# A change to a kernel

A Trainium2 kernel in raw Bass. Each change is traced through the code before it is run; then its result is given, and at the end why.

## The inputs

The reference program's inputs, by name, type and shape:

~~~text
x: float32 [8, 112, 512]
ctx_2048: float32 [8, 375, 512]
L0_xattn_q_w: float32 [512, 512]
L0_xattn_q_b: float32 [512]
L0_xattn_k_w: float32 [512, 512]
L0_xattn_k_b: float32 [512]
L0_xattn_v_w: float32 [512, 512]
L0_xattn_v_b: float32 [512]
L0_xattn_k_img_w: float32 [512, 512]
L0_xattn_k_img_b: float32 [512]
L0_xattn_v_img_w: float32 [512, 512]
L0_xattn_v_img_b: float32 [512]
L0_xattn_o_w: float32 [512, 512]
L0_xattn_o_b: float32 [512]
L0_xattn_norm_q_w: float32 [512]
L0_xattn_norm_k_w: float32 [512]
L0_xattn_norm_k_img_w: float32 [512]
L0_ffn_W1: float32 [8, 512, 1024]
L0_ffn_b1: float32 [8, 1024]
L0_ffn_W2: float32 [8, 1024, 1024]
L0_ffn_b2: float32 [8, 1024]
L0_ffn_W3: float32 [8, 1024, 512]
L0_ffn_b3: float32 [8, 512]
L0_ffn_Wg: float32 [512, 8]
L0_ffn_bg: float32 [8]
~~~

## The kernel

This version passes the check below. Parts that the changes do not touch are left out, as marked.

~~~python
from contextlib import ExitStack
import concourse.bass as bass
from concourse import mybir
F32 = mybir.dt.float32
F32R = mybir.dt.float32r
U32 = mybir.dt.uint32
I32 = mybir.dt.int32
ALU = mybir.AluOpType
ACT = mybir.ActivationFunctionType
AX = mybir.AxisListType
P = 128
B, L, D = 8, 112, 512
NC = D // P
NH, HD = 16, 32
IMG, KEYS = 257, 375
TXT = KEYS - IMG
IMGE = IMG + 1
KT = 3
TAIL = KEYS - 2 * P
TOK = L + KEYS
E, H = 8, 1024
T = B * L
BLOCK = 256
MAX_BLOCKS = (2 * T - E) // BLOCK + E
PIECE = 2048
PIECES = 8
LN_EPS, RMS_EPS = 1e-5, 1e-6
WQ, WKI, WK, WVI, WV, WO = range(6)
V_QB, V_KB, V_KIB, V_VB, V_VIB, V_NQ, V_NK, V_NKI = range(8)
SLOT = {n: i for i, n in enumerate(("k0", "k1", "xT", "k2", "o", "q", "k3", "v0", "ms", "v1", "rb", "v2"))}
FILL = {0: [("k0", 0, 4)], 1: [("k0", 4, 8), ("k1", 0, 2)], 2: [("k1", 2, 8)], 3: [("xT", 0, 1), ("k2", 0, 4)],
        4: [("o", 0, 2)], 5: [("o", 2, 4)], 6: [("k2", 4, 8), ("q", 0, 4)], 7: [("q", 4, 13)],
        8: [("q", 13, 16), ("k3", 0, 2)], 9: [("k3", 2, 8)], 10: [("v0", 0, 2)], 11: [("v0", 2, 4)],
        12: [("ms", 0, 1), ("v1", 0, 2)], 13: [("v1", 2, 4)], 14: [("rb", 0, 1), ("v2", 0, 2)], 15: [("v2", 2, 4)]}
GROUPS = {"k": 8, "x": 1, "q": 16, "o": 4, "v": 4, "m": 1, "r": 1}
STAGE_AT = {h: [n for n, lo, hi in f if hi == GROUPS[n[0]]] for h, f in FILL.items()}
CHUNKS = [range(0, 4), range(4, 8)] + [range(8 + 2 * i, 10 + 2 * i) for i in range(4)]
KEYS_REST = 15
LAG = 2
FIRST, LAST, DONE = 0, B - 1, B
def tile_use(name, b):
    i = SLOT[name]
    short = i - (i > SLOT["o"])
    if isinstance(b, int) and b <= FIRST:
        g = (b + 1) * (len(SLOT) - 1) + short
        return g % 3, g // 3
    if isinstance(b, int) and b >= LAST:
        g = 12 * LAST + 10 + (b - LAST)
        return g % 3, g // 3
    return (10 + i) % 3, 4 * b + (10 + i) // 3
AFTER = 12 * LAST + 12
ROWS = (MAX_BLOCKS + 1) * BLOCK // P
ZERO_STORES = 2 * -(-ROWS // B)
def cross_attention_moe(nc, x, ctxT, ctx_last, wT, vecs, o_b, wg, bg, experts, b12, b3, out):
    with ExitStack() as ctx:
        def sb(name, shape, dt=F32):
            return ctx.enter_context(nc.sbuf_tensor(name, shape, dt))
        def psum(name, shape):
            return ctx.enter_context(nc.psum_tensor(name, shape, F32))
        def sem(name):
            return ctx.enter_context(nc.semaphore(name))
        slots_d = nc.dram_tensor("slots_d", ((MAX_BLOCKS + 1) * BLOCK, D), F32).ap()
        y_d = nc.dram_tensor("y_d", (MAX_BLOCKS * BLOCK, D), F32).ap()
        x1_d = nc.dram_tensor("x1_d", (B, L, D), F32).ap()
        vlast_d = nc.dram_tensor("vlast_d", (B, D), F32).ap()
# ... lines 66 to 68 left out
        xn2 = sb("xn2", [P, B, D])
        xb, xn, xr, x1 = sb("xb", [P, D]), sb("xn", [P, D]), sb("xr", [P, D]), sb("x1", [P, D])
        xs2 = sb("xs2", [P, 2, NC, L], F32R)
        qn = sb("qn", [P, 2, NC, L])
# ... lines 73 to 80 left out
        pidx, lneps, mhalf = sb("pidx", [P, 1]), sb("lneps", [P, 1]), sb("mhalf", [P, 4])
        st1, mv1, ve1, rs1 = sb("st1", [P, 6]), sb("mv1", [P, 2]), sb("ve1", [P, 1]), sb("rs1", [P, 1])
        st2, mv2, ve2, rs2 = sb("st2", [P, 6]), sb("mv2", [P, 2]), sb("ve2", [P, 1]), sb("rs2", [P, 1])
        msb, rr = sb("msb", [P, 4]), sb("rr", [P, 4])
        nmax, sums, rsum = sb("nmax", [P, 4, 2]), sb("sums", [P, 4, 2]), sb("rsum", [P, 4, 2])
        xlT = sb("xlT", [P, NC, B])
        xl2 = sb("xl2", [P, 2, NC, B], F32R)
        vlast = x1[0:B, :]
        off = [0]
        def part(n):
            off[0] += n
            return scr[:, off[0] - n:off[0]]
# ... lines 93 to 132 left out
        EH = [w2[:, i * PIECE:(i + 1) * PIECE] for i in range(4)]
        EL = [w2[:, (4 + i) * PIECE:(5 + i) * PIECE] for i in range(4)]
# ... lines 135 to 147 left out
        S = {n: sem(n) for n in (
            "vec_in", "small_in", "aggr", "rows_done", "held", "experts_over", "wh_done", "wl_done", "xl_in", "xlh", "xll", "consts", "zeroed", "zero_stored",
            "vbias_done", "nq_done", "vlast_mm", "vlast_sb", "vlast_out",
            "x_in", "c_in", "ch_done", "cl_done", "xr_in", "xr_ob", "ln1_stats", "ln1_mv", "ln1_var", "ln1_rstd", "xn_done",
            "ln2_stats", "ln2_mv", "ln2_var", "ln2_rstd", "xn2_done", "xh_done", "xl_done",
            "squares", "sum_a", "sum_b", "r_done", "diag_done", "q_done", "k_done", "qz_done",
# ... lines 154 to 165 left out
        def taken(eng, name, b):
            bank, cnt = tile_use(name, b)
            eng.wait_ge(tile_free[bank], cnt + 1)
        block = ctx.enter_context(nc.Block())
        def bodies(eng, body):
            body(-1, 1)
            body(FIRST, 0)
            with eng.Fori(0, (B - 2) // 2) as i:
                body(2 * i + 1, 1)
                body(2 * i + 2, 0)
            body(LAST, 1)
            body(DONE, 0)
        fixed = lambda b, v: isinstance(b, int) and b == v
        has_prep = lambda b: not (fixed(b, LAST) or fixed(b, DONE))
        has_tail = lambda b: not (fixed(b, -1) or fixed(b, FIRST))
        has_heads = lambda b: not (fixed(b, -1) or fixed(b, DONE))
        def split_ctx(act, n):
            act.wait_ge(S["c_in"], 16 * n)
            act.activation(cH, cr, ACT.Copy).then_inc(S["ch_done"], 1)
        @block.sync
        def _(sp):
            sp.dma_start(vec[:, :, :], vecs).then_inc(S["vec_in"], 16)
            order = (WKI, WK, WQ, WVI, WV, WO)
            for i, m in enumerate(order):
                if i >= 2:
                    sp.wait_ge(S["wh_done"], i - 1)
                    sp.wait_ge(S["wl_done"], i - 1)
                sp.dma_start(raw_w[i % 2], wT[m]).then_inc(wraw_in[i % 2], 16)
                if i == 1:
                    sp.dma_start(cr, ctxT[0]).then_inc(S["c_in"], 16)
                    sp.dma_start(xb[0:L, :], x[0]).then_inc(S["x_in"], 16)
                    sp.dma_start(xlT[:, :, :], ctx_last).then_inc(S["xl_in"], 16)
            sp.wait_ge(S["zeroed"], 1)
            zero = xn2[:, :, :].rearrange("p b d -> p (b d)")
            for dst in (slots_d, y_d):
                rows = dst.shape[0] // P
                flat = dst.rearrange("(p r) d -> p (r d)", r=rows)
                for r in range(0, rows, B):
                    n = min(B, rows - r) * D
                    sp.dma_start(flat[:, r * D:r * D + n], zero[:, 0:n]).then_inc(S["zero_stored"], 16)
            sp.wait_ge(S["vlast_sb"], 1)
            sp.dma_start(vlast_d, vlast).then_inc(S["vlast_out"], 16)
            sp.wait_ge(S["vlast_out"], 16)
            def body(b, p):
                if has_prep(b):
                    if not isinstance(b, int) or b < LAST - 1:
                        sp.wait_ge(S["ch_done"], b + 2)
                        sp.wait_ge(S["cl_done"], b + 2)
                        sp.dma_start(cr, ctxT[bass.ds(b + 2, 1)].rearrange("a p c k -> (a p) c k")).then_inc(S["c_in"], 16)
                        sp.wait_ge(S["xn_done"], b + 2)
                        sp.dma_start(xb[0:L, :], x[bass.ds(b + 2, 1)].rearrange("a p d -> (a p) d")).then_inc(S["x_in"], 16)
                if has_tail(b):
                    taken(sp, "o", b)
                    sp.dma_start(x1_d[bass.ds(b - 1, 1)].rearrange("a p d -> (a p) d"), x1[0:L, :]).then_inc(S["x1_stored"], 16)
                if has_heads(b):
                    sp.dma_start(xr[0:L, :], x[bass.ds(b, 1)].rearrange("a p d -> (a p) d")).then_inc(S["xr_in"], 16)
                if has_prep(b):
                    taken(sp, "v2", b)
                    sp.dma_start(vn[0:1, 1 - p, KT - 1, :], vlast_d[bass.ds(b + 1, 1), :]).then_inc(S["vrow_in"], 16)
            body(-1, 1)
            body(FIRST, 0)
            with sp.Fori(0, (B - 2) // 2 - 1) as i:
                body(2 * i + 1, 1)
                body(2 * i + 2, 0)
            body(LAST - 2, 1)
            body(LAST - 1, 0)
            body(LAST, 1)
            body(DONE, 0)
            sp.wait_ge(S["scattered"], 16 * 2 * B)
# ... lines 235 to 237 left out
            for pc in range(PIECES):
                if pc >= 4:
                    sp.wait_ge(S["eh_done"], pc - 3)
                    sp.wait_ge(S["el_done"], pc - 3)
                sp.dma_start(raw[pc % 4], experts[bass.ds(e0, 1), pc].rearrange("a p n -> (a p) n")).then_inc(raw_in[pc % 4], 16)
            used = sp.value_load(ebi[0:1, MAX_BLOCKS + 1:MAX_BLOCKS + 2], min_val=1, max_val=MAX_BLOCKS)
            with sp.Fori(0, MAX_BLOCKS) as j:
                with sp.If(j < used):
                    e = sp.value_load(ebi[0:1, bass.ds(j + 1, 1)], min_val=0, max_val=E - 1)
                    sp.wait_ge(S["xT_ready"], j + 1)
                    sp.dma_start(xs, slots_d[bass.ds((j + 1) * BLOCK, BLOCK), :].rearrange("(t p) d -> p t d", p=P)).then_inc(S["xs_in"], 16)
                    for pc in range(PIECES):
                        sp.wait_ge(S["eh_done"], PIECES * j + pc + 5)
                        sp.wait_ge(S["el_done"], PIECES * j + pc + 5)
                        sp.dma_start(raw[pc % 4], experts[bass.ds(e, 1), pc].rearrange("a p n -> (a p) n")).then_inc(raw_in[pc % 4], 16)
                    sp.wait_ge(S["y_sb"], j + 1)
                    sp.dma_start(y_d[bass.ds(j * BLOCK, BLOCK), :].rearrange("(t p) d -> p t d", p=P), ys).then_inc(S["y_out"], 16)
                    sp.wait_ge(S["y_out"], 16 * (j + 1))
                    sp.sem_inc(S["held"], 1)
# ... lines 257 to 278 left out
        def _(pool):
# ... lines 280 to 287 left out
            pool.dma_start(bgr[:, :], bg.rearrange("(a d) -> a d", a=1).partition_broadcast(P)).then_inc(S["small_in"], 16)
            pool.dma_start(b12s[:, :, :], b12).then_inc(S["small_in"], 16)
            pool.memset(rs1[:, :], 0.0).then_inc(S["consts"], 1)
            pool.wait_ge(S["consts"], 1)
            def rstd(b_count, mv, ve, rs, tag):
                pool.wait_ge(S[tag + "_mv"], b_count)
                pool.tensor_tensor(ve[0:L, :], mv[0:L, 1:2], lneps[0:L, :], ALU.add).then_inc(S[tag + "_var"], 1)
                pool.wait_ge(S[tag + "_var"], b_count)
                pool.tensor_tensor(rs[0:L, :], ve[0:L, :], mhalf[0:L, 0:1], ALU.pow).then_inc(S[tag + "_rstd"], 1)
            def head_queries(b, p, c):
                pool.wait_ge(S["q_done"], b + 1)
                if not (fixed(b, 0) and c < 2):
                    pool.wait_ge(S["s_ready"], NH * b + 4 * (c - 1))
                pool.tensor_tensor(qz[:, c % 2, :, :], qn[:, p, c:c + 1, :].to_broadcast([P, 4, L]),
                                   rows_of[:, :].unsqueeze(2).to_broadcast([P, 4, L]), ALU.mult).then_inc(S["qz_done"], 1)
            def body(b, p):
                if has_heads(b):
                    head_queries(b, p, 1)
                if has_prep(b):
                    rstd(b + 2, mv1, ve1, rs1, "ln1")
                if has_heads(b):
                    if fixed(b, FIRST):
                        pool.wait_ge(S["small_in"], 64)
                    pool.wait_ge(S["xr_in"], 16 * (b + 1))
                    pool.tensor_tensor(xr[0:L, :], xr[0:L, :], obr[0:L, :], ALU.add).then_inc(S["xr_ob"], 1)
                    head_queries(b, p, 2)
                if has_tail(b):
                    rstd(b, mv2, ve2, rs2, "ln2")
                if has_heads(b):
                    head_queries(b, p, 3)
                if has_prep(b):
                    n = b + 1
                    pool.wait_ge(S["squares"], n + 1)
                    pool.tensor_tensor(sq[:, 0:2, :], sq[:, 0:2, :], sq[:, 2:4, :], ALU.add).then_inc(S["sum_a"], 1)
                    pool.wait_ge(S["sum_a"], n + 1)
                    pool.tensor_tensor(sq[:, 0, :], sq[:, 0, :], sq[:, 1, :], ALU.add).then_inc(S["sum_b"], 1)
                    taken(pool, "ms", b)
                    pool.tensor_tensor(rr[:, :], msb[:, :], mhalf[:, :], ALU.pow).then_inc(S["r_done"], 1)
                    pool.wait_ge(S["r_done"], n + 1)
                    if fixed(b, -1):
                        pool.wait_ge(S["nq_done"], 3)
                    pool.tensor_tensor(diag.rearrange("p (t n) -> p t n", t=4), ident[:, :].unsqueeze(1).to_broadcast([P, 4, P]),
                                       rr[:, :].unsqueeze(2).to_broadcast([P, 4, P]), ALU.mult).then_inc(S["diag_done"], 1)
                    head_queries(b + 1, 1 - p, 0)
# ... lines 332 to 334 left out
            for c in range(2):
                for b in range(B):
                    pool.indirect_dma_start(
                        out=slots_d, out_offset=bass.IndirectOffsetOnAxis(ap=slotu[0:L, c, b:b + 1], axis=0),
                        in_=xn2[0:L, b, :], in_offset=None).then_inc(S["scattered"], 16)
            pool.wait_ge(S["experts_over"], 1)
            for b in range(B):
                if b >= 4:
                    pool.wait_ge(S["fin_b"], b - 3)
                for c in range(2):
                    pool.indirect_dma_start(
                        out=fin[b % 4][1 + c][0:L, :], out_offset=None, in_=y_d,
                        in_offset=bass.IndirectOffsetOnAxis(ap=slotu[0:L, c, b:b + 1], axis=0)).then_inc(fin_in[b % 4], 16)
        @block.scalar
        def _(act):
            for i, m in enumerate((WKI, WK, WQ, WVI, WV, WO)):
                act.wait_ge(wraw_in[i % 2], 16 * (i // 2 + 1))
                act.activation(wH(m), raw_w[i % 2], ACT.Copy).then_inc(S["wh_done"], 1)
                if i == 1:
                    split_ctx(act, 1)
                    act.wait_ge(S["xl_in"], 16)
                    act.activation(xl2[:, 0, :, :], xlT[:, :, :], ACT.Copy).then_inc(S["xlh"], 1)
            def stage(name, b, p):
                n = b + 1
                if name == "o":
                    return
                bank, cnt = tile_use(name, b)
                if name == "xT":
                    act.wait_ge(tile_ready[bank], cnt + 1)
                    act.activation(xs2[:, 0, :, :], tiles[:, bank, 0:NC * L].rearrange("p (c q) -> p c q", c=NC),
                                   ACT.Copy).then_inc(S["xh_done"], 1)
                if name in ("v0", "v1", "v2"):
                    t = int(name[1])
                    rows = P if t < 2 else TAIL
                    act.wait_ge(tile_ready[bank], cnt + 1)
                    act.activation(vn[0:rows, 1 - p, t, :], tiles[0:rows, bank, :], ACT.Copy).then_inc(tile_free[bank], 1)
                if name == "k3":
                    taken(act, "k3", b)
                    act.activation(sq[:, :, L:TOK], kn[:, 1 - p, :, :], ACT.Square)
                    act.activation(sq[:, :, 0:L], qn[:, 1 - p, :, :], ACT.Square).then_inc(S["squares"], 1)
            def weigh(b, p, h):
                s = h % 4
                act.wait_ge(S["max_done"], NH * b + h + 1)
                act.activation(probs[0:L, s, 0:IMG], scores[0:L, h % 2, 0:IMG], ACT.Exp,
                               bias=nmax[0:L, s, 0:1], accum_out=sums[0:L, s, 0:1])
                act.activation(probs[0:L, s, IMG:KEYS], scores[0:L, h % 2, IMG:KEYS], ACT.Exp,
                               bias=nmax[0:L, s, 1:2], accum_out=sums[0:L, s, 1:2]).then_inc(S["exp_done"], 1)
            def take_transposed(b, h):
                act.wait_ge(S["t_ready"], NH * b + h + 1)
                if not (fixed(b, 0) and h < 8):
                    act.wait_ge(S["pv_ready"], NC * b + h // 4 - 1)
                act.activation(probT[:, h % 8, :, :], ptb[:, h % 2, 0:KT * L].rearrange("p (t q) -> p t q", t=KT),
                               ACT.Copy).then_inc(S["pt_done"], 1)
            def take_attended(b, g):
                act.wait_ge(S["pv_ready"], NC * b + g + 1)
                act.activation(a2[:, 0, g, :], pvb[:, 0:L], ACT.Identity, bias=vbias[:, g:g + 1]).then_inc(S["ah_done"], 1)
            def body(b, p):
                for h in range(NH):
                    if has_heads(b):
                        weigh(b, p, h)
                    if h < LAG:
                        if has_tail(b):
                            take_transposed(b - 1, NH - LAG + h)
                    elif has_heads(b):
                        take_transposed(b, h - LAG)
                    if h == 2 and has_tail(b):
                        take_attended(b - 1, 3)
                    if h in (6, 10, 14) and has_heads(b):
                        take_attended(b, (h - 6) // 4)
                    if h == 0 and has_prep(b) and not fixed(b, -1):
                        split_ctx(act, b + 2)
                    for name in STAGE_AT[h]:
                        if has_prep(b):
                            stage(name, b, p)
                    if fixed(b, -1) and h == 15:
                        act.wait_ge(S["vlast_mm"], 1)
                        act.activation(vlast, pvb[0:B, :], ACT.Copy).then_inc(S["vlast_sb"], 1)
                        act.wait_ge(S["vbias_done"], 1)
            bodies(act, body)
            for b in range(B):
                g = AFTER + b
                act.wait_ge(tile_ready[g % 3], g // 3 + 1)
# ... lines 417 to 424 left out
            def convert(use, slot):
                act.wait_ge(raw_in[slot], 16 * (use + 1))
                act.activation(EH[slot], raw[slot], ACT.Copy).then_inc(S["eh_done"], 1)
            def split_input(j):
                act.wait_ge(S["xT_ready"], j + 1)
                act.activation(xTH, xTb[:, :, :].rearrange("p b (c n) -> p (b c) n", n=BLOCK), ACT.Copy).then_inc(S["xTh_done"], 1)
# ... lines 431 to 436 left out
            with act.Fori(0, MAX_BLOCKS) as j:
                with act.If(j < used):
                    e = act.value_load(ebi[0:1, bass.ds(j, 1)], min_val=0, max_val=E - 1)
                    for pc in range(PIECES):
                        if pc < 6:
                            for m in CHUNKS[pc]:
                                act.wait_ge(S["hid_ready"], 16 * j + m + 1)
                                act.wait_ge(S["hl_done"], 16 * j + m + 1)
                                act.activation(gel[:, m % 4, :], hid[m % 4][:, 0:BLOCK], ACT.Gelu,
                                               bias=b12s[:, bass.ds(e, 1), m:m + 1].rearrange("p a o -> p (a o)")
                                               ).then_inc(S["gel_done"], 1)
                        if pc < 6:
                            act.wait_ge(S["hid_ready"], 16 * j + CHUNKS[pc][-1] + 1)
                        else:
                            act.wait_ge(S["y_piece"], 2 * j + pc - 5)
                        convert(2 * j + pc // 4 + 1, pc % 4)
# ... lines 453 to 455 left out
        def _(dve):
# ... lines 457 to 465 left out
            dve.tensor_tensor(vbias[:, :], vec[:, V_VB, :], vec[:, V_VIB, :], ALU.add).then_inc(S["vbias_done"], 1)
            def split_ctx_low(n):
                dve.wait_ge(S["ch_done"], n)
                dve.tensor_tensor(cL, cr, cH.bitcast(F32), ALU.subtract).then_inc(S["cl_done"], 1)
            def ln_stats(count, src, st, mv, tag):
                dve.bn_stats(st[0:L, :], src[0:L, :]).then_inc(S[tag + "_stats"], 1)
                dve.wait_ge(S[tag + "_stats"], count)
                dve.sem_inc(S["aggr"], 1)
                dve.bn_aggr(mv[0:L, :], st[0:L, :]).then_inc(S[tag + "_mv"], 1)
            def ln_apply(count, dst, src, mv, rs, tag, done):
                dve.wait_ge(S[tag + "_rstd"], count)
                dve.tensor_scalar(dst, src[0:L, :], mv[0:L, 0:1], rs[0:L, 0:1], ALU.subtract, ALU.mult).then_inc(S[done], 1)
            for i, m in enumerate((WKI, WK, WQ, WVI, WV, WO)):
                dve.wait_ge(S["wh_done"], i + 1)
                dve.tensor_tensor(wL(m), raw_w[i % 2], wH(m).bitcast(F32), ALU.subtract).then_inc(S["wl_done"], 1)
                if i == 1:
                    split_ctx_low(1)
                    dve.wait_ge(S["xlh"], 1)
                    dve.tensor_tensor(xl2[:, 1, :, :], xlT[:, :, :], xl2[:, 0, :, :].bitcast(F32), ALU.subtract).then_inc(S["xll"], 1)
            dve.wait_ge(S["wl_done"], 6)
            dve.memset(probs[:, :, KEYS:KT * P], 0.0)
            def normalise_keys(tile, p, chunks):
                for c in chunks:
                    k = kn[:, 1 - p, c, :]
                    dve.scalar_tensor_tensor(k[:, 0:IMG], k[:, 0:IMG], vec[:, V_NKI, c:c + 1], tile[:, L:L + IMG], ALU.mult, ALU.mult)
                    dve.scalar_tensor_tensor(k[:, IMG:KEYS], k[:, IMG:KEYS], vec[:, V_NK, c:c + 1], tile[:, L + IMG:TOK],
                                               ALU.mult, ALU.mult).then_inc(S["k_done"], 1)
            def stage(name, b, p):
                n = b + 1
                bank, cnt = tile_use("rb" if name == "rb_rest" else name, b)
                tile = tiles[:, bank, :]
                if name in ("v0", "v1", "v2"):
                    return
                if name == "o":
                    dve.wait_ge(tile_ready[bank], cnt + 1)
                    dve.wait_ge(S["xr_ob"], b)
                    dve.tensor_tensor(x1[0:L, :], tile[0:L, :], xr[0:L, :], ALU.add).then_inc(tile_free[bank], 1)
                    dve.wait_ge(tile_free[bank], cnt + 1)
                    ln_stats(b, x1, st2, mv2, "ln2")
                    return
                if name == "rb":
                    dve.wait_ge(tile_ready[bank], cnt + 1)
                    for c in range(NC):
                        q = qn[:, 1 - p, c, :]
                        last = dve.scalar_tensor_tensor(q, q, nq[:, c:c + 1], tile[:, 0:L], ALU.mult, ALU.mult)
                    last.then_inc(S["q_done"], 1)
                    normalise_keys(tile, p, (0, 1))
                    return
                if name == "rb_rest":
                    normalise_keys(tile, p, (2, 3))
                    dve.wait_ge(S["k_done"], NC * (n + 1))
                    dve.sem_inc(tile_free[bank], 1)
                    return
                if name == "xT":
                    dve.wait_ge(S["xh_done"], n + 1)
                    dve.tensor_tensor(xs2[:, 1, :, :], tile[:, 0:NC * L].rearrange("p (c q) -> p c q", c=NC),
                                      xs2[:, 0, :, :].bitcast(F32), ALU.subtract).then_inc(tile_free[bank], 1)
                    return
                dve.wait_ge(tile_ready[bank], cnt + 1)
                if name == "q":
                    dve.tensor_tensor(qn[:, 1 - p, :, :], tile[:, 0:NC * L].rearrange("p (c q) -> p c q", c=NC),
                                      vec[:, V_QB, :].unsqueeze(2).to_broadcast([P, NC, L]), ALU.add).then_inc(tile_free[bank], 1)
                elif name == "ms":
                    dve.tensor_scalar(msb[:, :], tile[:, 0:4], 1.0 / D, RMS_EPS, ALU.mult, ALU.add).then_inc(tile_free[bank], 1)
                else:
                    c = int(name[1])
                    dve.tensor_scalar(kn[:, 1 - p, c, 0:IMG], tile[:, 0:IMG], vec[:, V_KIB, c:c + 1], None, ALU.add)
                    dve.tensor_scalar(kn[:, 1 - p, c, IMG:KEYS], tile[:, IMGE:IMGE + TXT], vec[:, V_KB, c:c + 1], None,
                                      ALU.add).then_inc(tile_free[bank], 1)
            def maxima(b, h):
                dve.wait_ge(S["s_ready"], NH * b + h + 1)
                dve.tensor_reduce(nmax[0:L, h % 4, 0:1], scores[0:L, h % 2, 0:IMG], AX.X, ALU.max, negate=True)
                dve.tensor_reduce(nmax[0:L, h % 4, 1:2], scores[0:L, h % 2, IMG:KEYS], AX.X, ALU.max, negate=True).then_inc(S["max_done"], 1)
            def normalise(b, h):
                s = h % 4
                dve.wait_ge(S["exp_done"], NH * b + h + 1)
                dve.reciprocal(rsum[0:L, s, :], sums[0:L, s, :]).then_inc(S["rsum_done"], 1)
                dve.wait_ge(S["rsum_done"], NH * b + h + 1)
                dve.tensor_scalar(probs[0:L, s, 0:IMG], probs[0:L, s, 0:IMG], rsum[0:L, s, 0:1], None, ALU.mult)
                dve.tensor_scalar(probs[0:L, s, IMG:KEYS], probs[0:L, s, IMG:KEYS], rsum[0:L, s, 1:2], None,
                                  ALU.mult).then_inc(S["p_ready"], 1)
            def attended_low(b, g):
                dve.wait_ge(S["ah_done"], NC * b + g + 1)
                dve.scalar_tensor_tensor(a2[:, 1, g, :], pvb[:, 0:L], vbias[:, g:g + 1], a2[:, 0, g, :].bitcast(F32),
                                         ALU.add, ALU.subtract).then_inc(S["al_done"], 1)
            def body(b, p):
                for h in range(NH):
                    if has_heads(b):
                        maxima(b, h)
                    if h == 0:
                        if has_tail(b):
                            normalise(b - 1, NH - 1)
                    elif has_heads(b):
                        normalise(b, h - 1)
                    if h == 2 and has_tail(b):
                        attended_low(b - 1, 3)
                    if h in (6, 10, 14) and has_heads(b):
                        attended_low(b, (h - 6) // 4)
                    if h == 0 and has_prep(b):
                        if not fixed(b, -1):
                            split_ctx_low(b + 2)
                        dve.wait_ge(S["x_in"], 16 * (b + 2))
                        ln_stats(b + 2, xb, st1, mv1, "ln1")
                    if h == 2 and has_prep(b):
                        ln_apply(b + 2, xn[0:L, :], xb, mv1, rs1, "ln1", "xn_done")
                    for name in STAGE_AT[h]:
                        if (name == "o" and has_tail(b)) or (name != "o" and has_prep(b)):
                            stage(name, b, p)
                    if h == KEYS_REST and has_prep(b):
                        stage("rb_rest", b, p)
                    if h == 7 and has_tail(b):
                        if fixed(b, LAST) or fixed(b, DONE):
                            dst = xn2[0:L, b - 1, :]
                        else:
                            dst = xn2[0:L, bass.ds(b - 1, 1), :].rearrange("p a d -> p (a d)")
                            dve.wait_ge(S["zero_stored"], 16 * ZERO_STORES)
                        ln_apply(b, dst, x1, mv2, rs2, "ln2", "xn2_done")
                    if h == NH - 1 and has_tail(b):
                        dve.wait_ge(S["x1_stored"], 16 * b)
            bodies(dve, body)
            steps = [0]
            def after(ins):
                steps[0] += 1
                ins.then_inc(S["route"], 1)
                dve.wait_ge(S["route"], steps[0])
# ... lines 591 to 642 left out
            def convert(q, slot):
                dve.wait_ge(S["eh_done"], q + 1)
                dve.tensor_tensor(EL[slot], raw[slot], EH[slot].bitcast(F32), ALU.subtract).then_inc(S["el_done"], 1)
            def split_input(j):
                dve.wait_ge(S["xTh_done"], j + 1)
                dve.tensor_tensor(xTL, xTb[:, :, :].rearrange("p b (c n) -> p (b c) n", n=BLOCK), xTH.bitcast(F32), ALU.subtract).then_inc(S["xTl_done"], 1)
# ... lines 649 to 654 left out
            with dve.Fori(0, MAX_BLOCKS) as j:
                with dve.If(j < used):
                    e = dve.value_load(ebi[0:1, bass.ds(j, 1)], min_val=0, max_val=E - 1)
                    for pc in range(PIECES):
                        if pc < 6:
# ... lines 660 to 669 left out
                    dve.wait_ge(S["y_piece"], 2 * j + 2)
                    dve.tensor_tensor(ys, yb[:, :, :], b3s[:, bass.ds(e, 1), :].to_broadcast([P, 2, D]), ALU.add).then_inc(S["y_sb"], 1)
            for b in range(B):
                dve.wait_ge(fin_in[b % 4], 32 * (b // 4 + 1))
# ... lines 674 to 679 left out
        def _(pe):
            def three(out, wh, wl, xh, xl, start, stop):
                pe.matmul(out, wh, xh, start=start, stop=False)
                pe.matmul(out, wh, xl, start=False, stop=False)
                return pe.matmul(out, wl, xh, start=False, stop=stop)
            def stage(name, lo, hi, b, p):
                n = b + 1
                bank, cnt = tile_use(name, b)
                tile = tiles[:, bank, :]
                if lo == 0:
                    pe.wait_ge(tile_free[bank], cnt)
                if name == "xT":
                    pe.wait_ge(S["xn_done"], n + 1)
                    for c in range(NC):
                        mm = pe.transpose(tile[:, c * L:(c + 1) * L], xn[0:L, c * P:(c + 1) * P], ident[0:L, 0:L])
                elif name == "q":
                    if lo == 0:
                        taken(pe, "xT", b)
                    wh, wl = wv(WQ)
                    for i in range(lo, hi):
                        o, c = i // NC, i % NC
                        mm = three(tile[:, o * L:(o + 1) * L], wh[:, c, o * P:(o + 1) * P], wl[:, c, o * P:(o + 1) * P],
                                   xs2[:, 0, c, :], xs2[:, 1, c, :], c == 0, c == NC - 1)
                elif name[0] == "k":
                    o = int(name[1])
                    if lo == 0:
                        pe.wait_ge(S["cl_done"], n + 1)
                    for i in range(lo, hi):
                        c = i % NC
                        m, at, cols, to = ((WKI, 0, IMGE, 0), (WK, IMG, TXT, IMGE))[i // NC]
                        wh, wl = wv(m)
                        mm = three(tile[:, to:to + cols], wh[:, c, o * P:(o + 1) * P], wl[:, c, o * P:(o + 1) * P],
                                   cH[:, c, at:at + cols], cL[:, c, at:at + cols], c == 0, c == NC - 1)
                elif name[0] == "v":
                    t = int(name[1])
                    rows = P if t < 2 else TAIL
                    wh, wl = wv(WVI if t < 2 else WV)
                    for c in range(lo, hi):
                        ch, cl = cH[:, c, t * P:t * P + rows], cL[:, c, t * P:t * P + rows]
                        pe.matmul(tile[0:rows, :], ch, wh[:, c, :], start=(c == 0), stop=False)
                        pe.matmul(tile[0:rows, :], ch, wl[:, c, :], start=False, stop=False)
                        mm = pe.matmul(tile[0:rows, :], cl, wh[:, c, :], start=False, stop=(c == NC - 1))
                elif name == "ms":
                    pe.wait_ge(S["sum_b"], n + 1)
                    for t in range(4):
                        mm = pe.matmul(tile[:, t:t + 1], ssum[:, t * P:(t + 1) * P], ones[:, 0:1], start=True, stop=True)
                elif name == "rb":
                    pe.wait_ge(S["diag_done"], n + 1)
                    mm = pe.matmul(tile[:, :], ones[:, :], diag, start=True, stop=True)
                elif name == "o":
                    if lo == 0:
                        pe.wait_ge(S["al_done"], NC * b)
                    wh, wl = wv(WO)
                    for c in range(lo, hi):
                        pe.matmul(tile[0:L, :], a2[:, 0, c, :], wh[:, c, :], start=(c == 0), stop=False)
                        pe.matmul(tile[0:L, :], a2[:, 0, c, :], wl[:, c, :], start=False, stop=False)
                        mm = pe.matmul(tile[0:L, :], a2[:, 1, c, :], wh[:, c, :], start=False, stop=(c == NC - 1))
                if hi == GROUPS[name[0]]:
                    mm.then_inc(tile_ready[bank], 1)
            def score(b, p, h):
                if h % 4 == 0:
                    pe.wait_ge(S["qz_done"], NC * b + h // 4 + 1)
                    pe.wait_ge(S["k_done"], NC * b + h // 4 + 1)
                if not (fixed(b, 0) and h < 2):
                    pe.wait_ge(S["exp_done"], NH * b + h - 1)
                pe.matmul(scores[0:L, h % 2, 0:KEYS], qz[:, (h // 4) % 2, h % 4, :], kn[:, p, h // 4, :], start=True, stop=True).then_inc(S["s_ready"], 1)
            def transpose(b, h):
                pe.wait_ge(S["p_ready"], NH * b + h + 1)
                if not (fixed(b, 0) and h < 2):
                    pe.wait_ge(S["pt_done"], NH * b + h - 1)
                for t in range(KT):
                    mm = pe.transpose(ptb[:, h % 2, t * L:(t + 1) * L], probs[0:L, h % 4, t * P:(t + 1) * P], ident[0:L, 0:L])
                mm.then_inc(S["t_ready"], 1)
            def attend(b, p, g):
                pe.wait_ge(S["pt_done"], NH * b + 4 * g + 4)
                if g == 0:
                    pe.wait_ge(S["vrow_in"], 16 * (b + 1))
                pe.wait_ge(S["al_done"], NC * b + g)
                for t in range(KT):
                    rows = P if t < 2 else TAIL
                    for i in range(4):
                        h = 4 * g + i
                        mm = pe.matmul(pvb[HD * i:HD * i + HD, 0:L], vn[0:rows, p, t, HD * h:HD * h + HD],
                                       probT[0:rows, h % 8, t, :], start=(t == 0), stop=(t == KT - 1))
                mm.then_inc(S["pv_ready"], 1)
            def body(b, p):
                if fixed(b, -1):
                    pe.wait_ge(S["nq_done"], 3)
                    pe.wait_ge(S["wl_done"], 2)
                for h in range(NH):
                    if has_heads(b):
                        score(b, p, h)
                    if h < LAG:
                        if has_tail(b):
                            transpose(b - 1, NH - LAG + h)
                    elif has_heads(b):
                        transpose(b, h - LAG)
                    for name, lo, hi in FILL[h]:
                        if (name == "o" and has_tail(b)) or (name != "o" and has_prep(b)):
                            if fixed(b, -1) and (name, lo) == ("q", 0):
                                pe.wait_ge(S["wl_done"], 3)
                            if fixed(b, -1) and (name, lo) == ("v0", 0):
                                pe.wait_ge(S["wl_done"], 5)
                            stage(name, lo, hi, b, p)
                    if h == 2 and has_tail(b):
                        attend(b - 1, 1 - p, 3)
                    if h in (6, 10, 14) and has_heads(b):
                        attend(b, p, (h - 6) // 4)
                if fixed(b, -1):
                    pe.wait_ge(S["xll"], 1)
                    pe.wait_ge(S["wl_done"], 6)
                    wh, wl = wv(WVI)
                    for c in range(NC):
                        pe.matmul(pvb[0:B, :], xl2[:, 0, c, :], wh[:, c, :], start=(c == 0), stop=False)
                        pe.matmul(pvb[0:B, :], xl2[:, 0, c, :], wl[:, c, :], start=False, stop=False)
                        mm = pe.matmul(pvb[0:B, :], xl2[:, 1, c, :], wh[:, c, :], start=False, stop=(c == NC - 1))
                    mm.then_inc(S["vlast_mm"], 1)
                    pe.wait_ge(S["vlast_sb"], 1)
            bodies(pe, body)
            pe.wait_ge(S["small_in"], 64)
            def gate_in(b):
                g = AFTER + b
                pe.wait_ge(S["xn2_done"], b + 1)
                pe.wait_ge(tile_free[g % 3], g // 3)
                for c in range(NC):
                    mm = pe.transpose(tiles[:, g % 3, c * L:(c + 1) * L], xn2[0:L, b, c * P:(c + 1) * P], ident[0:L, 0:L])
                mm.then_inc(tile_ready[g % 3], 1)
            def gate(b):
                g = AFTER + b
                pe.wait_ge(tile_free[g % 3], g // 3 + 1)
                for c in range(NC):
                    mm = pe.matmul(scores[0:L, 0, b * E:(b + 1) * E], xt[:, b % 2, c, :], wgs[:, c, :], start=(c == 0), stop=(c == NC - 1))
                mm.then_inc(S["gate_ready"], 1)
# ... lines 813 to 821 left out
            def turn(j):
                pe.wait_ge(S["xs_in"], 16 * (j + 1))
                pe.wait_ge(S["xTl_done"], j)
                for c in range(NC):
                    for t in range(2):
                        mm = pe.transpose(xTb[:, c // 2, (c % 2) * BLOCK + t * P:(c % 2) * BLOCK + (t + 1) * P],
                                          xs[:, t, c * P:(c + 1) * P], ident[:, :])
                mm.then_inc(S["xT_ready"], 1)
            turn(0)
            used = pe.value_load(ebi[0:1, MAX_BLOCKS + 1:MAX_BLOCKS + 2], min_val=1, max_val=MAX_BLOCKS)
            with pe.Fori(0, MAX_BLOCKS) as j:
                with pe.If(j < used):
                    pe.wait_ge(S["xTl_done"], j + 1)
                    for pc in range(PIECES):
                        pe.wait_ge(S["el_done"], PIECES * j + pc + 1)
                        slot = pc % 4
                        if pc < 6:
                            width, K, per = (512, NC, 4) if pc < 2 else (256, 8, 2)
                            wh = EH[slot].rearrange("p (c n) -> p c n", n=width)
                            wl = EL[slot].rearrange("p (c n) -> p c n", n=width)
                            vh, vl = (xTH, xTL) if pc < 2 else (hH[0], hL[0])
                            for i in range(per):
                                m = 4 * pc + i if pc < 2 else 8 + 2 * (pc - 2) + i
                                pe.wait_ge(S["gel_done"], 16 * j + m + 1)
                                for c in range(K):
                                    if pc == 2 and i == 0:
                                        pe.wait_ge(S["hl_done"], 16 * j + c + 5)
                                    mm = three(hid[m % 4][:, 0:BLOCK], wh[:, c, i * P:(i + 1) * P], wl[:, c, i * P:(i + 1) * P],
                                               vh[:, c, :], vl[:, c, :], c == 0, c == K - 1)
                                mm.then_inc(S["hid_ready"], 1)
                        else:
                            if pc == 6:
                                turn(j + 1)
# ... lines 855 to 865 left out
def kernel(**inputs):
# ... lines 867 to 872 left out
    def col(v):
        return v.reshape(NC, P).T
    def wt(w):
        return w.T.reshape(NC, P, D).transpose(1, 0, 2).reshape(P, NC * D)
# ... lines 877 to 897 left out
    for i, v in enumerate(ins):
        v = _np.ascontiguousarray(v)
        arrays[f"in_{i}_dram"] = v
        args.append(nc.dram_tensor(f"in_{i}_dram", v.shape, _mybir.dt.from_np(v.dtype), kind="ExternalInput").ap())
    args.append(nc.dram_tensor("out_0_dram", (B, L, D), _mybir.dt.float32, kind="ExternalOutput").ap())
# ... lines 903 to 906 left out
~~~

## The check

Each version is built for the chip and then run in the instruction-level simulator with its race detector on. The run must end, and the outputs must be finite and agree with the reference within bounds. A version can fail by a data race, a semaphore race, a deadlock, NaN or inf, wrong values, a read of memory that it has not written, or a refusal by the build. The simulator fills memory that was never written with NaN and refuses most reads of bytes that still belong to an earlier tile.

## Change 1, to the kernel above

~~~diff
--- before.py
+++ after.py
@@ -27,15 +27,15 @@
 LN_EPS, RMS_EPS = 1e-5, 1e-6
 WQ, WKI, WK, WVI, WV, WO = range(6)
 V_QB, V_KB, V_KIB, V_VB, V_VIB, V_NQ, V_NK, V_NKI = range(8)
-SLOT = {n: i for i, n in enumerate(("k0", "k1", "xT", "k2", "o", "q", "k3", "v0", "ms", "v1", "rb", "v2"))}
-FILL = {0: [("k0", 0, 4)], 1: [("k0", 4, 8), ("k1", 0, 2)], 2: [("k1", 2, 8)], 3: [("xT", 0, 1), ("k2", 0, 4)],
-        4: [("o", 0, 2)], 5: [("o", 2, 4)], 6: [("k2", 4, 8), ("q", 0, 4)], 7: [("q", 4, 13)],
-        8: [("q", 13, 16), ("k3", 0, 2)], 9: [("k3", 2, 8)], 10: [("v0", 0, 2)], 11: [("v0", 2, 4)],
-        12: [("ms", 0, 1), ("v1", 0, 2)], 13: [("v1", 2, 4)], 14: [("rb", 0, 1), ("v2", 0, 2)], 15: [("v2", 2, 4)]}
+SLOT = {n: i for i, n in enumerate(("xT", "q", "k0", "k1", "o", "k2", "k3", "v0", "ms", "v1", "rb", "v2"))}
+FILL = {0: [("xT", 0, 1), ("q", 0, 6)], 1: [("q", 6, 16)], 2: [("k0", 0, 4)], 3: [("k0", 4, 8), ("k1", 0, 2)],
+        4: [("o", 0, 2)], 5: [("o", 2, 4)], 6: [("k1", 2, 8)], 7: [("k2", 0, 4)],
+        8: [("k2", 4, 8), ("k3", 0, 2)], 9: [("k3", 2, 8)], 10: [("v0", 0, 2)], 11: [("v0", 2, 4), ("ms", 0, 1)],
+        12: [("v1", 0, 2)], 13: [("rb", 0, 1), ("v1", 2, 4)], 14: [("v2", 0, 2)], 15: [("v2", 2, 4)]}
 GROUPS = {"k": 8, "x": 1, "q": 16, "o": 4, "v": 4, "m": 1, "r": 1}
 STAGE_AT = {h: [n for n, lo, hi in f if hi == GROUPS[n[0]]] for h, f in FILL.items()}
 CHUNKS = [range(0, 4), range(4, 8)] + [range(8 + 2 * i, 10 + 2 * i) for i in range(4)]
-KEYS_REST = 15
+KEYS_REST = 14
 LAG = 2
 FIRST, LAST, DONE = 0, B - 1, B
 def tile_use(name, b):
@@ -185,15 +185,16 @@
         @block.sync
         def _(sp):
             sp.dma_start(vec[:, :, :], vecs).then_inc(S["vec_in"], 16)
-            order = (WKI, WK, WQ, WVI, WV, WO)
+            order = (WQ, WKI, WK, WVI, WV, WO)
             for i, m in enumerate(order):
                 if i >= 2:
                     sp.wait_ge(S["wh_done"], i - 1)
                     sp.wait_ge(S["wl_done"], i - 1)
                 sp.dma_start(raw_w[i % 2], wT[m]).then_inc(wraw_in[i % 2], 16)
+                if i == 0:
+                    sp.dma_start(xb[0:L, :], x[0]).then_inc(S["x_in"], 16)
                 if i == 1:
                     sp.dma_start(cr, ctxT[0]).then_inc(S["c_in"], 16)
-                    sp.dma_start(xb[0:L, :], x[0]).then_inc(S["x_in"], 16)
                     sp.dma_start(xlT[:, :, :], ctx_last).then_inc(S["xl_in"], 16)
             sp.wait_ge(S["zeroed"], 1)
             zero = xn2[:, :, :].rearrange("p b d -> p (b d)")
@@ -203,17 +204,19 @@
                 for r in range(0, rows, B):
                     n = min(B, rows - r) * D
                     sp.dma_start(flat[:, r * D:r * D + n], zero[:, 0:n]).then_inc(S["zero_stored"], 16)
-            sp.wait_ge(S["vlast_sb"], 1)
-            sp.dma_start(vlast_d, vlast).then_inc(S["vlast_out"], 16)
-            sp.wait_ge(S["vlast_out"], 16)
             def body(b, p):
                 if has_prep(b):
                     if not isinstance(b, int) or b < LAST - 1:
                         sp.wait_ge(S["ch_done"], b + 2)
                         sp.wait_ge(S["cl_done"], b + 2)
                         sp.dma_start(cr, ctxT[bass.ds(b + 2, 1)].rearrange("a p c k -> (a p) c k")).then_inc(S["c_in"], 16)
-                        sp.wait_ge(S["xn_done"], b + 2)
-                        sp.dma_start(xb[0:L, :], x[bass.ds(b + 2, 1)].rearrange("a p d -> (a p) d")).then_inc(S["x_in"], 16)
+                    sp.wait_ge(S["xn_done"], b + 2)
+                    row = LAST if fixed(b, LAST - 1) else b + 2
+                    sp.dma_start(xb[0:L, :], x[bass.ds(row, 1)].rearrange("a p d -> (a p) d")).then_inc(S["x_in"], 16)
+                if fixed(b, -1):
+                    sp.wait_ge(S["vlast_sb"], 1)
+                    sp.dma_start(vlast_d, vlast).then_inc(S["vlast_out"], 16)
+                    sp.wait_ge(S["vlast_out"], 16)
                 if has_tail(b):
                     taken(sp, "o", b)
                     sp.dma_start(x1_d[bass.ds(b - 1, 1)].rearrange("a p d -> (a p) d"), x1[0:L, :]).then_inc(S["x1_stored"], 16)
@@ -294,6 +297,7 @@
                 pool.tensor_tensor(ve[0:L, :], mv[0:L, 1:2], lneps[0:L, :], ALU.add).then_inc(S[tag + "_var"], 1)
                 pool.wait_ge(S[tag + "_var"], b_count)
                 pool.tensor_tensor(rs[0:L, :], ve[0:L, :], mhalf[0:L, 0:1], ALU.pow).then_inc(S[tag + "_rstd"], 1)
+            rstd(1, mv1, ve1, rs1, "ln1")
             def head_queries(b, p, c):
                 pool.wait_ge(S["q_done"], b + 1)
                 if not (fixed(b, 0) and c < 2):
@@ -303,8 +307,6 @@
             def body(b, p):
                 if has_heads(b):
                     head_queries(b, p, 1)
-                if has_prep(b):
-                    rstd(b + 2, mv1, ve1, rs1, "ln1")
                 if has_heads(b):
                     if fixed(b, FIRST):
                         pool.wait_ge(S["small_in"], 64)
@@ -316,6 +318,7 @@
                 if has_heads(b):
                     head_queries(b, p, 3)
                 if has_prep(b):
+                    rstd(b + 3, mv1, ve1, rs1, "ln1")
                     n = b + 1
                     pool.wait_ge(S["squares"], n + 1)
                     pool.tensor_tensor(sq[:, 0:2, :], sq[:, 0:2, :], sq[:, 2:4, :], ALU.add).then_inc(S["sum_a"], 1)
@@ -347,7 +350,7 @@
                         in_offset=bass.IndirectOffsetOnAxis(ap=slotu[0:L, c, b:b + 1], axis=0)).then_inc(fin_in[b % 4], 16)
         @block.scalar
         def _(act):
-            for i, m in enumerate((WKI, WK, WQ, WVI, WV, WO)):
+            for i, m in enumerate((WQ, WKI, WK, WVI, WV, WO)):
                 act.wait_ge(wraw_in[i % 2], 16 * (i // 2 + 1))
                 act.activation(wH(m), raw_w[i % 2], ACT.Copy).then_inc(S["wh_done"], 1)
                 if i == 1:
@@ -390,6 +393,10 @@
                 act.activation(a2[:, 0, g, :], pvb[:, 0:L], ACT.Identity, bias=vbias[:, g:g + 1]).then_inc(S["ah_done"], 1)
             def body(b, p):
                 for h in range(NH):
+                    if h == 0 and has_prep(b):
+                        stage("xT", b, p)
+                        if not fixed(b, -1):
+                            split_ctx(act, b + 2)
                     if has_heads(b):
                         weigh(b, p, h)
                     if h < LAG:
@@ -401,10 +408,8 @@
                         take_attended(b - 1, 3)
                     if h in (6, 10, 14) and has_heads(b):
                         take_attended(b, (h - 6) // 4)
-                    if h == 0 and has_prep(b) and not fixed(b, -1):
-                        split_ctx(act, b + 2)
                     for name in STAGE_AT[h]:
-                        if has_prep(b):
+                        if name != "xT" and has_prep(b):
                             stage(name, b, p)
                     if fixed(b, -1) and h == 15:
                         act.wait_ge(S["vlast_mm"], 1)
@@ -475,9 +480,13 @@
             def ln_apply(count, dst, src, mv, rs, tag, done):
                 dve.wait_ge(S[tag + "_rstd"], count)
                 dve.tensor_scalar(dst, src[0:L, :], mv[0:L, 0:1], rs[0:L, 0:1], ALU.subtract, ALU.mult).then_inc(S[done], 1)
-            for i, m in enumerate((WKI, WK, WQ, WVI, WV, WO)):
+            dve.wait_ge(S["x_in"], 16)
+            ln_stats(1, xb, st1, mv1, "ln1")
+            for i, m in enumerate((WQ, WKI, WK, WVI, WV, WO)):
                 dve.wait_ge(S["wh_done"], i + 1)
                 dve.tensor_tensor(wL(m), raw_w[i % 2], wH(m).bitcast(F32), ALU.subtract).then_inc(S["wl_done"], 1)
+                if i == 0:
+                    ln_apply(1, xn[0:L, :], xb, mv1, rs1, "ln1", "xn_done")
                 if i == 1:
                     split_ctx_low(1)
                     dve.wait_ge(S["xlh"], 1)
@@ -550,6 +559,8 @@
                                          ALU.add, ALU.subtract).then_inc(S["al_done"], 1)
             def body(b, p):
                 for h in range(NH):
+                    if h == 0 and has_prep(b):
+                        stage("xT", b, p)
                     if has_heads(b):
                         maxima(b, h)
                     if h == 0:
@@ -561,15 +572,15 @@
                         attended_low(b - 1, 3)
                     if h in (6, 10, 14) and has_heads(b):
                         attended_low(b, (h - 6) // 4)
-                    if h == 0 and has_prep(b):
-                        if not fixed(b, -1):
-                            split_ctx_low(b + 2)
-                        dve.wait_ge(S["x_in"], 16 * (b + 2))
-                        ln_stats(b + 2, xb, st1, mv1, "ln1")
-                    if h == 2 and has_prep(b):
-                        ln_apply(b + 2, xn[0:L, :], xb, mv1, rs1, "ln1", "xn_done")
+                    if h == 0 and has_prep(b) and not fixed(b, -1):
+                        split_ctx_low(b + 2)
+                    if h == 7 and has_prep(b):
+                        dve.wait_ge(S["x_in"], 16 * (b + 3))
+                        ln_stats(b + 3, xb, st1, mv1, "ln1")
+                    if h == 11 and has_prep(b):
+                        ln_apply(b + 3, xn[0:L, :], xb, mv1, rs1, "ln1", "xn_done")
                     for name in STAGE_AT[h]:
-                        if (name == "o" and has_tail(b)) or (name != "o" and has_prep(b)):
+                        if (name == "o" and has_tail(b)) or (name not in ("o", "xT") and has_prep(b)):
                             stage(name, b, p)
                     if h == KEYS_REST and has_prep(b):
                         stage("rb_rest", b, p)
@@ -765,8 +776,10 @@
             def body(b, p):
                 if fixed(b, -1):
                     pe.wait_ge(S["nq_done"], 3)
-                    pe.wait_ge(S["wl_done"], 2)
+                    pe.wait_ge(S["wl_done"], 1)
                 for h in range(NH):
+                    if h == 0 and has_prep(b):
+                        stage("xT", 0, 1, b, p)
                     if has_heads(b):
                         score(b, p, h)
                     if h < LAG:
@@ -775,8 +788,8 @@
                     elif has_heads(b):
                         transpose(b, h - LAG)
                     for name, lo, hi in FILL[h]:
-                        if (name == "o" and has_tail(b)) or (name != "o" and has_prep(b)):
-                            if fixed(b, -1) and (name, lo) == ("q", 0):
+                        if (name == "o" and has_tail(b)) or (name not in ("o", "xT") and has_prep(b)):
+                            if fixed(b, -1) and (name, lo) == ("k0", 0):
                                 pe.wait_ge(S["wl_done"], 3)
                             if fixed(b, -1) and (name, lo) == ("v0", 0):
                                 pe.wait_ge(S["wl_done"], 5)
~~~

### Trace

1. The diff, hunk by hunk.
 - Constants: new `SLOT` order and `FILL`; `KEYS_REST` goes from 15 to 14. This touches three `tiles` banks and `tile_ready`/`tile_free`.
 - Sync preamble: weights in order WQ, WKI, WK, WVI, WV, WO; `x[0]` loads at i == 0.
 - Sync body: the `xb` load runs for every prep body, with `row` clamped; the vlast store moves into body -1.
 - Pool: `rstd(1)` before the bodies, and `rstd(b + 3)` after `head_queries(b, p, 3)`.
 - Scalar: weight order; xT stage, then `split_ctx`, at the top of h 0.
 - Vector: early `ln_stats(1)`/`ln_apply(1)`; xT at the top; stats at h 7 and apply at h 11.
 - PE: `wl_done` thresholds 1 and 3; xT at the top.

2. Bank numbering. "o" keeps index 4. For b = -1, g is 0..10; for b = 0 it is 11..21. For b = 1, g = 22+i, up to 33. For b = 6 it is 82..93; the last "o" tiles are 94 and 95; `AFTER` is 96. There is no gap or repeat.

3. Does PE ask for a tile before its predecessor three back can be freed? Steady trip, slots: xT(0) needs old v1(9), freed by Scalar at h 13. q(1) needs old rb(10), freed at h 14. k0(2) needs v2(11), freed at h 15. k1(3) at h 3 needs xT. o(4) at h 4 needs q, freed at h 1. k2(5) at h 7 needs k0, h 3. k3(6) at h 8 needs k1, h 6. v0(7) at h 10 needs o, h 5. ms(8) at h 11 needs k2, h 8. v1(9) at h 12 needs k3, h 9. rb(10) at h 13 needs v0, h 11. v2(11) at h 14 needs ms, h 11. All come earlier.

4. Same question without "o". Body -1: k2 = 4 needs q = 1, k3 = 5 needs k0 = 2, v0 = 6 needs k1 = 3, ms = 7 needs k2, v1 = 8 needs k3, rb = 9 needs v0, v2 = 10 needs ms. Body 0: xT 11 needs v1 8, q 12 needs rb 9. Body 1: xT 22 needs v1 19. Interleaved accumulations (k1 around o, v0 then ms, v1 around rb) lie in neighbouring g, so in different banks; a `start` in one cannot clear the other's bits.

5. Is xT staged twice or never? `FILL[0]` still lists it, but PE and Vector loops use `name not in ("o", "xT")`, and Scalar uses `name != "xT"`. Each engine calls it once at h 0 under `has_prep`.

6. Weight thresholds. Vector's `wl_done` is 1 = WQ, 2 = WKI, 3 = WK, 4 = WVI, 5 = WV, 6 = WO. PE waits 1 before q, 3 at ("k0", 0), 5 at ("v0", 0), 6 before vlast. Each covers its operands. Sync, Scalar and Vector use the same order, so `raw_w[i % 2]` and `wraw_in` agree.

7. Counts of the LN1 chain. `x_in`: one preamble load plus eight in bodies -1..6, total 9. Vector waits 16, then `16 * (b + 3)`: 32 at b = -1, 64 at b = 1, 144 at b = 6. Pool makes `rstd` 1 and then 2..9; `xn_done` matches. Sync at b = 6 would index row 8, but `row = LAST if fixed(b, LAST - 1)` gives 7. Sync runs 1..4 in its Fori and 5, 6 as ints, so the clamp applies. The context load still stops at b = 5, row 7.

8. Can `xb` be overwritten while it is read? Sync waits `xn_done` b+2 before the load; that increment sits on the apply that read the previous row. Body b's Vector stats then wait for the full new count. Only one x load is in flight, so no partial increments mix.

9. Can `xn` be overwritten while PE transposes it? The write for count b+3 is at h 11. Before it, Vector's xT stage waited `xh_done` n+1, Scalar's copy waited `tile_ready`, and that increment is on the last transpose. PE's next transpose waits `xn_done` b+3. `mv1` and `rs1`: the next `bn_aggr` waits `ln1_stats`, posted by a `bn_stats` that follows an apply that waited `ln1_rstd`, and Pool's next write to `rs1` waits the newer `ln1_mv`, emitted after that apply on Vector's in-order queue.

10. `xs2` in the new position: Scalar writes half 0 after `tile_ready` of the new xT, later on PE than the previous q matmuls. The Trainium skill says matmuls complete in program order, so those reads are over. Vector's half follows `xh_done`; PE's q waits `taken(pe, "xT", b)`.

11. q is now stored at h 1 instead of h 8. Could Pool still be reading `qn[:, 1 - p]` for batch b-... in `head_queries(b - 1, ., 3)`? Correction of indices: body b writes parity 1-p, which batch b-1 used. Vector passes `maxima(b, 0)` first, which needs `s_ready` 16b+1; PE's score needs `qz_done` 4b+1, and Pool's count 4b+1 comes after its count 4b, the c = 3 read of batch b-1. That closes it. In body 0 parity 1 has no earlier reader. `kn` writes at h 3 follow `maxima(b - 1, 15)`, so all scores on it are done.

12. Squares: Scalar waits `taken(act, "k3", b)`; q was stored earlier on Vector, so both operands exist. rb multiplies `qn` only after diag, which follows `squares`. `rb_rest` at h 14 follows rb at h 13, and its wait `NC * (n + 1)` counts four per batch: 4 at n = 0. Scores of the next batch need 4b+1..4b+4, met.

13. Context split. Scalar now writes `cH` at the top of h 0. The previous batch's last `cH` reader is v2; Scalar waited its `tile_ready` at h 15. `cL` follows `ch_done`. `c_in` b+2 is issued by Sync in body b-1. No gap.

14. Deadlock over the new waits? Vector in the preamble waits `ln1_rstd` 1; Pool's call needs `ln1_mv` 1, already posted, and `consts`. Pool's lines 280 to 287 and Vector's 457 to 465 are left out, but Pool's `rstd(1)` was already the first body work. In body b Pool reaches `rstd(b + 3)` after `s_ready` 16b+8 (PE h 7); Vector applies at h 11. PE's ms at h 11 needs `sum_b`, whose chain needs Vector h 7 and h 9 and Scalar h 9. PE's rb at h 13 needs diag, from Vector ms at h 11. No edge points forward.

15. Sync in body -1: previously the vlast wait stood before it. Now x[1] is issued first, so Vector's h 7 wait for 32 is met while `vlast_sb` still lies ahead. The `vlast_d` read into `vn` follows `vlast_out`. `x1` is next written in body 1, behind `xr_ob`, behind Sync's xr load, behind `vlast_out`.

16. Does the earlier start touch a buffer overlaid on `raw_w`? Before `wl_done` 6 the new writers touch `xn`, `xs2`, `xb` and the small LN tiles, each from its own `sb(...)`; Sync's context load in body -1 may now also write `cr` that early. Layout lines 93 to 132 are partly left out; Vector's other body writes still follow all six weight splits. PE's `nq_done` wait remains.

17. Weighing: no fault was found. The riskiest new access is the early q write to `qn` at h 1, closed by `pe.wait_ge(S["qz_done"], NC * b + h // 4 + 1)` through `maxima(b, 0)`; next is the ninth x load, closed by the `row` clamp. The residual doubt is unseen preamble and layout lines. The forecast is a pass.

Verdict before the run: it passes the check (chance of passing: 88 in 100).

### Result

The version passed the check.

## Why change 1 passed

A near version deadlocked:

~~~text
DeadlockException: Deadlock detected!
simulate(): machine quiescent with 17 timeline(s) still parked — deadlock:
  core 0 I-1711: parked on SemWait { wait: SyncWait { sync_type: semaphore, id: 119, ant_name: Some("x_in"), wait_mode: sem_ge_imm, wait_value: Some(32), wait_reg: None }, receive_overhead_ns: 7 }
  core 0 I-3133: parked on SemWait { wait: SyncWait { sync_type: semaphore, id: 184, ant_name: Some("tile_free1"), wait_mode: sem_ge_imm, wait_value: Some(2), wait_reg: None }, receive_overhead_ns: 12 }
[cut]
~~~

From that version to this one:

~~~diff
--- before.py
+++ after.py
@@ -205,7 +205,4 @@
                     n = min(B, rows - r) * D
                     sp.dma_start(flat[:, r * D:r * D + n], zero[:, 0:n]).then_inc(S["zero_stored"], 16)
-            sp.wait_ge(S["vlast_sb"], 1)
-            sp.dma_start(vlast_d, vlast).then_inc(S["vlast_out"], 16)
-            sp.wait_ge(S["vlast_out"], 16)
             def body(b, p):
                 if has_prep(b):
@@ -217,4 +214,8 @@
                     row = LAST if fixed(b, LAST - 1) else b + 2
                     sp.dma_start(xb[0:L, :], x[bass.ds(row, 1)].rearrange("a p d -> (a p) d")).then_inc(S["x_in"], 16)
+                if fixed(b, -1):
+                    sp.wait_ge(S["vlast_sb"], 1)
+                    sp.dma_start(vlast_d, vlast).then_inc(S["vlast_out"], 16)
+                    sp.wait_ge(S["vlast_out"], 16)
                 if has_tail(b):
                     taken(sp, "o", b)
~~~

The change asks for `x[1]` one body earlier. In body -1 Vector now waits at h 7 for `x_in` 16 * (b + 3) = 32, while the preamble supplies only 16. The second 16 come from Sync's `xb` load in body -1, so nothing before that load may depend on the end of body -1.

`vlast_sb` does depend on it: Scalar posts it at h 15 after `vlast_mm`, which PE posts after its loop over h. This version issues the load first and only then waits for `vlast_sb`, under `if fixed(b, -1):`.

The near version waited for `vlast_sb` ahead of every body. The message shows `x_in` parked at 32, which is Vector's h 7 wait. Vector therefore never frees k2 at h 8. The tile ms has g = 7 (bank 1, cnt 2), so PE's h 11 wait needs `tile_free1` at 2. That is likely the second parked line, as the message gives no engine; Sync's own wait is not among the lines shown. PE never posts `vlast_mm`, which closes the cycle.

The kernel before the change could keep the vlast wait first, because body -1 then asked `x_in` only for 16 * (b + 2) = 16. The deciding rule comes from the code: Sync runs its waits in program order, and a load behind a wait cannot feed that wait. The message confirms the stall.

The trace in hindsight. The forecast was right. Step 15 decided it: "x[1] is issued first, so Vector's h 7 wait for 32 is met while `vlast_sb` still lies ahead". Step 7 supplies the counts, which recount correctly: nine loads, waits of 32, 64 and 144, and a clamp from row 8 to row 7.

Steps 14 and 16 rest in part on left-out preamble and layout lines. The pass settles both doubts for the simulator only; a run on a chip is not run.

To carry over. When a change makes a prologue body wait for a prefetch one batch further ahead, list every wait that stands before that load on its issuing queue, and check that none needs an event later than the consumer's new wait.
